# Splitting the first one-hot table's load and high/low split into two parts, and reordering the start-up work

A Trainium2 kernel in raw Bass, reviewed for correctness before it was run.

## The reference

~~~python
import numpy as np
import jax
import jax.numpy as jnp
def _softmax(x, axis=-1):
    return jax.nn.softmax(x, axis=axis)
def _gelu(x):
    return jax.nn.gelu(x, approximate=True)
def _silu(x):
    return jax.nn.silu(x)
def _sigmoid(x):
    return jax.nn.sigmoid(x)
def _layernorm(x, axis=-1, eps=1e-05):
    m = jnp.mean(x, axis=axis, keepdims=True)
    v = jnp.var(x, axis=axis, keepdims=True)
    return (x - m) / jnp.sqrt(v + eps)
def _scatter_add(tgt, idx, src, axis=0):
    return tgt.at[idx].add(src)
def _segment_sum(src, seg, n):
    return jax.ops.segment_sum(src, seg, n)
kernel_name = 'mk_dlrm_tower_d1_rec_r8_40f16d'
def setup_inputs(seed: int=0):
    np.random.seed(seed)
    _w = jnp.asarray
    def _rec_inputs():
        import jax
        import jax.numpy as jnp
        _tk = jax.random.key(seed)
        ids = jnp.stack([jax.random.randint(jax.random.fold_in(_tk, 200 + f), (512,), 0, v, jnp.int32) for f, v in enumerate([1000, 12500, 1250, 1000, 125000, 1250, 12500, 1000, 1000, 1250, 1250, 12500, 1250, 1000, 12500, 1250, 1250, 1000, 12500, 1000, 1250, 1250, 12500, 1250, 12500, 12500])], axis=1)
        tbl_0 = 0.05 * jax.random.normal(jax.random.fold_in(_tk, 500 + 0), (1000, 128), jnp.float32)
        tbl_1 = 0.05 * jax.random.normal(jax.random.fold_in(_tk, 500 + 1), (12500, 128), jnp.float32)
        tbl_2 = 0.05 * jax.random.normal(jax.random.fold_in(_tk, 500 + 2), (1250, 128), jnp.float32)
        tbl_3 = 0.05 * jax.random.normal(jax.random.fold_in(_tk, 500 + 3), (1000, 128), jnp.float32)
        tbl_4 = 0.05 * jax.random.normal(jax.random.fold_in(_tk, 500 + 4), (125000, 128), jnp.float32)
        tbl_5 = 0.05 * jax.random.normal(jax.random.fold_in(_tk, 500 + 5), (1250, 128), jnp.float32)
        tbl_6 = 0.05 * jax.random.normal(jax.random.fold_in(_tk, 500 + 6), (12500, 128), jnp.float32)
        tbl_7 = 0.05 * jax.random.normal(jax.random.fold_in(_tk, 500 + 7), (1000, 128), jnp.float32)
        tbl_8 = 0.05 * jax.random.normal(jax.random.fold_in(_tk, 500 + 8), (1000, 128), jnp.float32)
        tbl_9 = 0.05 * jax.random.normal(jax.random.fold_in(_tk, 500 + 9), (1250, 128), jnp.float32)
        tbl_10 = 0.05 * jax.random.normal(jax.random.fold_in(_tk, 500 + 10), (1250, 128), jnp.float32)
        tbl_11 = 0.05 * jax.random.normal(jax.random.fold_in(_tk, 500 + 11), (12500, 128), jnp.float32)
        tbl_12 = 0.05 * jax.random.normal(jax.random.fold_in(_tk, 500 + 12), (1250, 128), jnp.float32)
        tbl_13 = 0.05 * jax.random.normal(jax.random.fold_in(_tk, 500 + 13), (1000, 128), jnp.float32)
        tbl_14 = 0.05 * jax.random.normal(jax.random.fold_in(_tk, 500 + 14), (12500, 128), jnp.float32)
        tbl_15 = 0.05 * jax.random.normal(jax.random.fold_in(_tk, 500 + 15), (1250, 128), jnp.float32)
        tbl_16 = 0.05 * jax.random.normal(jax.random.fold_in(_tk, 500 + 16), (1250, 128), jnp.float32)
        tbl_17 = 0.05 * jax.random.normal(jax.random.fold_in(_tk, 500 + 17), (1000, 128), jnp.float32)
        tbl_18 = 0.05 * jax.random.normal(jax.random.fold_in(_tk, 500 + 18), (12500, 128), jnp.float32)
        tbl_19 = 0.05 * jax.random.normal(jax.random.fold_in(_tk, 500 + 19), (1000, 128), jnp.float32)
        tbl_20 = 0.05 * jax.random.normal(jax.random.fold_in(_tk, 500 + 20), (1250, 128), jnp.float32)
        tbl_21 = 0.05 * jax.random.normal(jax.random.fold_in(_tk, 500 + 21), (1250, 128), jnp.float32)
        tbl_22 = 0.05 * jax.random.normal(jax.random.fold_in(_tk, 500 + 22), (12500, 128), jnp.float32)
        tbl_23 = 0.05 * jax.random.normal(jax.random.fold_in(_tk, 500 + 23), (1250, 128), jnp.float32)
        tbl_24 = 0.05 * jax.random.normal(jax.random.fold_in(_tk, 500 + 24), (12500, 128), jnp.float32)
        tbl_25 = 0.05 * jax.random.normal(jax.random.fold_in(_tk, 500 + 25), (12500, 128), jnp.float32)
        _rk = jax.random.fold_in(_tk, 7)
        r_dense_output = -0.000520686 + 1.00062 * jax.random.normal(jax.random.fold_in(_rk, 101), (512, 128), jnp.float32)
        W_top1 = 0.0405887 * jax.random.normal(jax.random.fold_in(_tk, 801), (607, 512), jnp.float32)
        W_top2 = 0.0441942 * jax.random.normal(jax.random.fold_in(_tk, 802), (512, 256), jnp.float32)
        W_top3 = 0.0625 * jax.random.normal(jax.random.fold_in(_tk, 803), (256, 1), jnp.float32)
        b_top1 = jnp.zeros((512,), jnp.float32)
        b_top2 = jnp.zeros((256,), jnp.float32)
        return (r_dense_output, ids, tbl_0, tbl_1, tbl_2, tbl_3, tbl_4, tbl_5, tbl_6, tbl_7, tbl_8, tbl_9, tbl_10, tbl_11, tbl_12, tbl_13, tbl_14, tbl_15, tbl_16, tbl_17, tbl_18, tbl_19, tbl_20, tbl_21, tbl_22, tbl_23, tbl_24, tbl_25, W_top1, b_top1, W_top2, b_top2, W_top3)
    r_dense_output, ids, tbl_0, tbl_1, tbl_2, tbl_3, tbl_4, tbl_5, tbl_6, tbl_7, tbl_8, tbl_9, tbl_10, tbl_11, tbl_12, tbl_13, tbl_14, tbl_15, tbl_16, tbl_17, tbl_18, tbl_19, tbl_20, tbl_21, tbl_22, tbl_23, tbl_24, tbl_25, W_top1, b_top1, W_top2, b_top2, W_top3 = _rec_inputs()
    def _L0_rec_setup():
        import jax, jax.numpy as jnp
        import numpy as np
        B, NUM_SPARSE, D = (2048, 26, 128)
        key = jax.random.key(seed)
        k1, k2 = jax.random.split(key)
        dense_output = jax.random.normal(k1, (B, D), dtype=jnp.float32)
        embeddings = jax.random.normal(k2, (B, NUM_SPARSE, D), dtype=jnp.float32)
        return {'dense_output': dense_output, 'embeddings': embeddings}
    _L0_rec_all = _L0_rec_setup()
    _L0_rec_in = {k: v for k, v in _L0_rec_all.items() if k in ()}
    del _L0_rec_all
    return {'r_dense_output': r_dense_output, 'ids': ids, 'tbl_0': tbl_0, 'tbl_1': tbl_1, 'tbl_2': tbl_2, 'tbl_3': tbl_3, 'tbl_4': tbl_4, 'tbl_5': tbl_5, 'tbl_6': tbl_6, 'tbl_7': tbl_7, 'tbl_8': tbl_8, 'tbl_9': tbl_9, 'tbl_10': tbl_10, 'tbl_11': tbl_11, 'tbl_12': tbl_12, 'tbl_13': tbl_13, 'tbl_14': tbl_14, 'tbl_15': tbl_15, 'tbl_16': tbl_16, 'tbl_17': tbl_17, 'tbl_18': tbl_18, 'tbl_19': tbl_19, 'tbl_20': tbl_20, 'tbl_21': tbl_21, 'tbl_22': tbl_22, 'tbl_23': tbl_23, 'tbl_24': tbl_24, 'tbl_25': tbl_25, 'W_top1': W_top1, 'b_top1': b_top1, 'W_top2': W_top2, 'b_top2': b_top2, 'W_top3': W_top3}
def reference(r_dense_output, ids, tbl_0, tbl_1, tbl_2, tbl_3, tbl_4, tbl_5, tbl_6, tbl_7, tbl_8, tbl_9, tbl_10, tbl_11, tbl_12, tbl_13, tbl_14, tbl_15, tbl_16, tbl_17, tbl_18, tbl_19, tbl_20, tbl_21, tbl_22, tbl_23, tbl_24, tbl_25, W_top1, b_top1, W_top2, b_top2, W_top3):
    import jax
    import jax.numpy as jnp
    def _L0_rec_ref(dense_output, embeddings):
        import jax, jax.numpy as jnp
        import numpy as np
        B, NUM_SPARSE, D = (2048, 26, 128)
        combined = jnp.concatenate([dense_output[:, None, :], embeddings], axis=1)
        interactions = jnp.einsum('bfd,bgd->bfg', combined, combined)
        F = combined.shape[1]
        iu, ju = jnp.triu_indices(F, k=1)
        interactions_flat = interactions[:, iu, ju]
        return jnp.concatenate([dense_output, interactions_flat], axis=1)
    e = jnp.stack([tbl_0[ids[:, 0]], tbl_1[ids[:, 1]], tbl_2[ids[:, 2]], tbl_3[ids[:, 3]], tbl_4[ids[:, 4]], tbl_5[ids[:, 5]], tbl_6[ids[:, 6]], tbl_7[ids[:, 7]], tbl_8[ids[:, 8]], tbl_9[ids[:, 9]], tbl_10[ids[:, 10]], tbl_11[ids[:, 11]], tbl_12[ids[:, 12]], tbl_13[ids[:, 13]], tbl_14[ids[:, 14]], tbl_15[ids[:, 15]], tbl_16[ids[:, 16]], tbl_17[ids[:, 17]], tbl_18[ids[:, 18]], tbl_19[ids[:, 19]], tbl_20[ids[:, 20]], tbl_21[ids[:, 21]], tbl_22[ids[:, 22]], tbl_23[ids[:, 23]], tbl_24[ids[:, 24]], tbl_25[ids[:, 25]]], axis=1)
    z = _L0_rec_ref(r_dense_output, e)
    z = z.reshape(z.shape[0], -1)
    h = jnp.concatenate([z, r_dense_output], axis=1)
    h = jnp.maximum(h @ W_top1 + b_top1, 0.0)
    h = jnp.maximum(h @ W_top2 + b_top2, 0.0)
    y = h @ W_top3
    return y
_drawn_inputs = setup_inputs
def setup_inputs(seed=0):
    import zlib
    import numpy as np
    out = dict(_drawn_inputs(seed))
    spreads = {'b_top1': (0.0, 0.1), 'b_top2': (0.0, 0.1)}
    factors = {}
    for name, (base, spread) in spreads.items():
        noise = np.random.default_rng([zlib.crc32(name.encode()), seed]).standard_normal(out[name].shape)
        drawn = base * np.exp(spread * noise) if base else spread * noise
        out[name] = jnp.asarray(drawn.astype(out[name].dtype))
    for name, factor in factors.items():
        out[name] = (out[name] * factor).astype(out[name].dtype)
    return out
~~~

## The kernel before

This version passed the check below.

~~~python
from contextlib import ExitStack
import concourse.bass as bass
from concourse import mybir
F32 = mybir.dt.float32
F32R = mybir.dt.float32r
BF16 = mybir.dt.bfloat16
I32 = mybir.dt.int32
ALU = mybir.AluOpType
ACT = mybir.ActivationFunctionType
P = 128
D = 128
BATCH = 512
TILES = BATCH // P
ROWS = [1000, 12500, 1250, 1000, 125000, 1250, 12500, 1000, 1000, 1250, 1250, 12500, 1250, 1000, 12500, 1250, 1250,
        1000, 12500, 1000, 1250, 1250, 12500, 1250, 12500, 12500]
TABLES = len(ROWS)
SLOTS = 32
USED = TABLES + 1
H1, H2 = 512, 256
HOT_FROM = [(0, 0), (3, 0), (7, 0), (8, 0), (13, 0), (17, 0), (19, 0), (2, 0)]
ONEHOT = [f for f, _ in HOT_FROM]
FROM = [t * P for _, t in HOT_FROM]
NHOT = len(ONEHOT)
ORDER = ONEHOT + [f for f in range(TABLES) if f not in ONEHOT]
HOT_IN = [sum(first <= t for _, first in HOT_FROM) for t in range(TILES)]
TP = 125
DEPTH = [ROWS[f] // TP for f in ONEHOT]
DEPTHS = (8, 10)
MAXDEPTH = max(DEPTHS)
BY_SCALAR = 1
HOT_BEFORE = [sum(d - BY_SCALAR for d in DEPTH[:j]) for j in range(NHOT + 1)]
SLOT_FEATURE = [0] + [1 + f for f in ORDER]
QUAD = 4
ROW_UNITS = [[range(q, min(q + QUAD, TABLES)) for q in range(HOT_IN[t], TABLES, QUAD)] for t in range(TILES)]
GROUPS = P // QUAD
CHUNK = 8
CHUNKS = GROUPS // CHUNK
PITCH = 128
GCOLS = USED - 1
PAIRS = USED * (USED - 1) // 2
KT = 3
KP = PAIRS // KT
GRAM_BANK_TILE = TILES - 2
WARM_UP = 16
RAW_RING, SPLIT_RING, IDS_RING, HOT_RING, X_RING = 3, 2, 3, 6, 4
def packed_blocks():
    half, b = 14, 7
    blocks = [((g0, 1, ng), (f0, 0, nf)) for g0, ng, f0, nf in
              [(half, USED - half, 0, half), (b, b, 0, b), (3 * b, USED - 3 * b, half, b)]]
    for r in range(1, b):
        m = sum(1 for i in range(4) if i * b + r < USED)
        blocks.append(((r, b, m), (0, b, r)))
    return blocks
def packed_pairs():
    return [(g0 + i * gs, f0 + i * fs + j)
            for (g0, gs, ng), (f0, fs, nf) in packed_blocks() for i in range(ng) for j in range(nf)]
def schedule():
    rows = [[("rows", t, u) for u in range(len(ROW_UNITS[t]))] for t in range(TILES)]
    early = rows[0] + rows[1]
    steps = [("hot", 0, 0)]
    for j in range(1, NHOT):
        steps += [("hot", j, 0), early[j - 1]]
    steps.insert(-2, early[NHOT - 1])
    steps += early[NHOT:]
    late = 3
    for step in ("gram 0", "gram 1", "pairs 0", "turn 1", "l1 0", "pairs 1", "rows 2", "l2 0", "gram 2",
                 "turn 2", "l1 1", "l3 0", "pairs 2", rows[3][:late], "l1 2", rows[3][late:], "gram 3", "turn 3",
                 "l2 1", "l2 2", "l3 1", "pairs 3", "l1 3", "l3 2", "l2 3", "l3 3"):
        if isinstance(step, list):
            steps += step
            continue
        kind, t = step.split()
        steps += rows[int(t)] if kind == "rows" else [(kind, int(t), 0)]
        if step == "gram 0":
            steps.append(("turn", 0, 0))
    return steps
STEPS = schedule()
X_UNITS = [s for s in STEPS if s[0] in ("hot", "rows", "pairs")]
X_INDEX = {s: n for n, s in enumerate(X_UNITS)}
def banks():
    at, n = [], 0
    for kind, _, _ in STEPS:
        if kind == "gram":
            n = 0
        elif kind in ("hot", "rows", "pairs"):
            at.append(n % X_RING)
            n += 1
    return at
X_BANK = banks()
BY_VECTOR = [s[0] == "pairs" or (s[0] == "rows" and s[1] >= 2 and s[2] % 2 == 1) for s in X_UNITS]
def copies(n, by_vector):
    return BY_VECTOR[:n].count(by_vector)
def products_before(step):
    return len([s for s in STEPS[:STEPS.index(step)] if s[0] == "gram"])
def units_for(t):
    before = STEPS[:STEPS.index(("gram", t, 0))]
    return 1 + max(n for n, s in enumerate(X_UNITS) if s in before and
                   (s[0] == "hot" or s[:2] == ("rows", t) or X_BANK[n] >= 2))
def build(nc, gather_ids, hot_ids, consts, tables, dense_t, w_dense, w_dense2, w_pairs, b1, w2, b2, w3, out):
    with ExitStack() as ctx:
        def sb(name, shape, dt=F32):
            return ctx.enter_context(nc.sbuf_tensor(name, shape, dt))
        def psum(name, shape, dt=F32):
            return ctx.enter_context(nc.psum_tensor(name, shape, dt))
        def sem(name):
            return ctx.enter_context(nc.semaphore(name))
        idx = sb("idx", [P, TILES, TABLES], I32)
        ident_s = sb("ident", [P, P])
        ident = ident_s[:]
        numbers = sb("numbers", [TP, 4 * MAXDEPTH])
        row_number, minus_row_number = [
            {d: numbers[:, (i + s) * MAXDEPTH:(i + s + 1) * MAXDEPTH] for i, d in enumerate(DEPTHS)} for s in (0, 2)]
        rows = sb("rows", [P, TILES, TABLES - HOT_IN[0], D])
        raw = sb("raw", [TP, RAW_RING, MAXDEPTH, D])
        hi = sb("hi", [TP, SPLIT_RING, MAXDEPTH, D], F32R)
        lo = sb("lo", [TP, SPLIT_RING, MAXDEPTH, D], F32R)
        ids_b = sb("ids_b", [TP, IDS_RING, BATCH], I32)
        hot = sb("hot", [TP, HOT_RING, BATCH], F32R)
        hot_s = sb("hot_s", [TP, 2, BY_SCALAR, BATCH], F32R)
        distance = sb("distance", [TP, BATCH])
        zeros = sb("zeros", [P, BATCH // 2])
        dense = sb("dense", [P, BATCH])
        x_t = sb("x_t", [P, BATCH, SLOTS])
        prod = sb("prod", [P, 2, GCOLS, GROUPS])
        PW = 4 * 7 * (SLOTS + 1)
        prod_b = sb("prod_b", [P, PW])
        packed = sb("packed", [P, 2, PAIRS])
        z_t = sb("z_t", [P, 2, KT, P])
        wd = sb("wd", [P, H1])
        wd2 = sb("wd2", [P, H1])
        wds = sb("wds", [P, H1])
        wp = sb("wp", [P, KT, H1])
        w2s = sb("w2s", [P, H1 // P, H2])
        w3s = sb("w3s", [P, H2 // P])
        b2s = sb("b2s", [P, H2 // P])
        h1 = sb("h1", [P, 2, H1])
        h2 = sb("h2", [P, 2, H2])
        y = sb("y", [1, BATCH])
        ps_g = [psum(f"ps_g{i}", [P, CHUNK, PITCH]) for i in range(2)]
        ps_x = [psum(f"ps_x{i}", [P, BATCH])[:] for i in range(2)]
        ps_x += [ps_g[0][:, i * (CHUNK // 2):(i + 1) * (CHUNK // 2), :].rearrange("p c n -> p (c n)") for i in range(2)]
        ps_l23 = psum("ps_l23", [P, 512])
        ps_l1 = psum("ps_l1", [P, H1])
        ps_l23 = [ps_x[2] if t == GRAM_BANK_TILE else ps_l23[:] for t in range(TILES)]
        idx_in = sem("idx_in")
        numbers_in = sem("numbers_in")
        ident_in = sem("ident_in")
        raw_in = [sem(f"raw_in{i}") for i in range(RAW_RING)]
        ids_in = [sem(f"ids_in{i}") for i in range(IDS_RING)]
        dense_in = sem("dense_in")
        wd_in = sem("wd_in")
        wp_in = sem("wp_in")
        w2_in = sem("w2_in")
        rows_in = [[sem(f"rows_in{t}_{u}") for u in range(len(ROW_UNITS[t]))] for t in range(TILES)]
        pad_set = sem("pad_set")
        dense_set = sem("dense_set")
        ones_set = sem("ones_set")
        wd_summed = sem("wd_summed")
        hi_ready = sem("hi_ready")
        lo_ready = sem("lo_ready")
        hot_ready = sem("hot_ready")
        hot_used = sem("hot_used")
        hot_s_ready = sem("hot_s_ready")
        distance_ready = sem("distance_ready")
        zeros_set = sem("zeros_set")
        x_ready = sem("x_ready")
        x_copied = {False: sem("x_copied_by_scalar"), True: sem("x_copied_by_vector")}
        gram_ready = sem("gram_ready")
        gram_copied = sem("gram_copied")
        turned = sem("turned")
        pairs_packed = sem("pairs_packed")
        l1_ready = sem("l1_ready")
        h1_ready = sem("h1_ready")
        l2_ready = sem("l2_ready")
        h2_ready = sem("h2_ready")
        l3_ready = sem("l3_ready")
        y_ready = sem("y_ready")
        out_done = sem("out_done")
        def x_places(unit):
            kind, a, u = unit
            bank = ps_x[X_BANK[X_INDEX[unit]]]
            if kind == "hot":
                return x_t[:, FROM[a]:, 1 + a], bank[:, FROM[a]:]
            g = ROW_UNITS[a][u]
            return (x_t[:, a * P:(a + 1) * P, 1 + g[0]:1 + g[-1] + 1],
                    bank[:, 0:len(g) * P].rearrange("d (s b) -> d b s", b=P))
        NBLOCKS = len(packed_blocks())
        block = ctx.enter_context(nc.Block())
        @block.sync
        def _(sp):
            sp.dma_start(idx[:], gather_ids).then_inc(idx_in, 16)
            for j in range(NHOT):
                if j >= RAW_RING:
                    sp.wait_ge(lo_ready, j - RAW_RING + 1)
                sp.dma_start(raw[:, j % RAW_RING, 0:DEPTH[j], :],
                             tables[ONEHOT[j]].rearrange("(p k) d -> p k d", p=TP)).then_inc(raw_in[j % RAW_RING], 16)
                if j >= IDS_RING:
                    sp.wait_ge(hot_ready, HOT_BEFORE[j - IDS_RING + 1])
                    sp.wait_ge(hot_s_ready, BY_SCALAR * (j - IDS_RING + 1))
                sp.dma_start(ids_b[:, j % IDS_RING, :],
                             hot_ids[j:j + 1, :].to_broadcast([TP, BATCH])).then_inc(ids_in[j % IDS_RING], 16)
                if j == 0:
                    sp.dma_start(numbers[:], consts[0:TP, P:]).then_inc(numbers_in, 16)
                if j == 1:
                    sp.dma_start(ident_s[:], consts[:, 0:P]).then_inc(ident_in, 16)
                    sp.dma_start(dense[:], dense_t).then_inc(dense_in, 16)
                if j == NHOT - 1:
                    sp.dma_start(wd[:], w_dense).then_inc(wd_in, 16)
                    sp.dma_start(wd2[:], w_dense2).then_inc(wd_in, 16)
                    sp.dma_start(wp[0:KP, :, :], w_pairs.rearrange("(k p) n -> p k n", p=KP)).then_inc(wp_in, 16)
                    sp.dma_start(wp[KP:KP + 1, KT - 1, :], b1).then_inc(wp_in, 16)
                    sp.dma_start(w2s[:], w2.rearrange("(k p) n -> p k n", p=P)).then_inc(w2_in, 16)
                    sp.dma_start(w3s[:], w3).then_inc(w2_in, 16)
                    sp.dma_start(b2s[:], b2).then_inc(w2_in, 16)
            sp.wait_ge(y_ready, TILES)
            sp.dma_start(out, y[:]).then_inc(out_done, 16)
            sp.wait_ge(out_done, 16)
        @block.gpsimd
        def _(pool):
            pool.wait_ge(idx_in, 16)
            for t in range(TILES):
                for u, unit in enumerate(ROW_UNITS[t]):
                    for g in unit:
                        pool.indirect_dma_start(rows[:, t, g - HOT_IN[0], :], None, tables[ORDER[g]],
                                                bass.IndirectOffsetOnAxis(idx[:, t, g:g + 1], 0)
                                                ).then_inc(rows_in[t][u], 16)
        @block.tensor
        def _(pe):
            def x_bank(unit):
                n = X_INDEX[unit]
                grams = products_before(unit)
                if X_BANK[n] >= 2 and grams:
                    pe.wait_ge(gram_copied, QUAD * CHUNKS * grams)
                if X_BANK[n] in X_BANK[:n]:
                    m = max(m for m in range(n) if X_BANK[m] == X_BANK[n])
                    pe.wait_ge(x_copied[BY_VECTOR[m]], copies(m + 1, BY_VECTOR[m]))
                return ps_x[X_BANK[n]]
            def hot_rows(j):
                bank = x_bank(("hot", j, 0))
                pe.wait_ge(hi_ready, j + 1)
                pe.wait_ge(lo_ready, j + 1)
                for k in range(DEPTH[j]):
                    n, ks = HOT_BEFORE[j] + k, k - (DEPTH[j] - BY_SCALAR)
                    if ks < 0:
                        pe.wait_ge(hot_ready, n + 1)
                        one_hot = hot[:, n % HOT_RING, :]
                    else:
                        pe.wait_ge(hot_s_ready, BY_SCALAR * j + ks + 1)
                        one_hot = hot_s[:, j % 2, ks, :]
                    pe.matmul(bank[:, FROM[j]:], hi[:, j % SPLIT_RING, k, :], one_hot[:, FROM[j]:],
                              start=(k == 0), stop=False)
                    last = pe.matmul(bank[:, FROM[j]:], lo[:, j % SPLIT_RING, k, :], one_hot[:, FROM[j]:],
                                     start=False, stop=(k == DEPTH[j] - 1))
                    if ks < 0:
                        last.then_inc(hot_used, 1)
                last.then_inc(x_ready, 1)
            def gathered_rows(t, u):
                bank = x_bank(("rows", t, u))
                pe.wait_ge(ident_in, 16)
                pe.wait_ge(rows_in[t][u], 16 * len(ROW_UNITS[t][u]))
                for i, g in enumerate(ROW_UNITS[t][u]):
                    last = pe.transpose(bank[:, i * P:(i + 1) * P], rows[:, t, g - HOT_IN[0], :], ident)
                last.then_inc(x_ready, 1)
            def gram(t):
                units = units_for(t)
                for by_vector in (False, True):
                    if copies(units, by_vector):
                        pe.wait_ge(x_copied[by_vector], copies(units, by_vector))
                if t == 0:
                    pe.wait_ge(pad_set, 1)
                    pe.wait_ge(dense_set, 1)
                x = x_t[:, t * P:(t + 1) * P, :].rearrange("d (i q) s -> d i q s", q=QUAD)
                for c in range(CHUNKS):
                    n = t * CHUNKS + c
                    if n >= 2:
                        pe.wait_ge(gram_copied, QUAD * (n - 1))
                    for i in range(CHUNK):
                        last = pe.matmul(ps_g[n % 2][:, i, 0:QUAD * GCOLS],
                                         x[:, c * CHUNK + i, :, :].rearrange("d q s -> d (q s)"),
                                         x[:, c * CHUNK + i, :, 1:USED], start=True, stop=True)
                    last.then_inc(gram_ready, 1)
            def turn_pairs(t):
                bank = x_bank(("pairs", t, 0))
                pe.wait_ge(pairs_packed, NBLOCKS * (t + 1))
                for k in range(KT):
                    last = pe.transpose(bank[0:KP, k * P:(k + 1) * P], packed[:, t % 2, k * KP:(k + 1) * KP], ident)
                last.then_inc(x_ready, 1)
            def layer1(t):
                if t == 0:
                    pe.wait_ge(wd_summed, 1)
                    pe.wait_ge(wp_in, 32)
                    pe.wait_ge(ones_set, 1)
                if t >= 1:
                    pe.wait_ge(h1_ready, t)
                for k in range(-1, KT):
                    if k == 0:
                        pe.wait_ge(x_copied[True], copies(X_INDEX[("pairs", t, 0)] + 1, True))
                    for n in range(H1 // P):
                        o, cols = ps_l1[:, n * P:(n + 1) * P], slice(n * P, (n + 1) * P)
                        if k < 0:
                            pe.matmul(o, wds[:, cols], dense[:, t * P:(t + 1) * P], start=(n == 0), stop=False,
                                      skip_group_check=True)
                        else:
                            kp = KP + (k == KT - 1)
                            last = pe.matmul(o, wp[0:kp, k, cols], z_t[0:kp, t % 2, k, :], start=False,
                                             stop=(k == KT - 1), skip_group_check=True)
                last.then_inc(l1_ready, 1)
            def layer2(t):
                if t == 0:
                    pe.wait_ge(w2_in, 48)
                elif t == GRAM_BANK_TILE:
                    pe.wait_ge(gram_copied, QUAD * (CHUNKS * TILES - 1))
                else:
                    pe.wait_ge(y_ready, t - 1 if t - 1 == GRAM_BANK_TILE else t)
                pe.wait_ge(h1_ready, t + 1)
                for n in range(H2 // P):
                    for k in range(H1 // P):
                        last = pe.matmul(ps_l23[t][:, n * P:(n + 1) * P], w2s[:, k, n * P:(n + 1) * P],
                                         h1[:, t % 2, k * P:(k + 1) * P], start=(k == 0), stop=(k == H1 // P - 1))
                last.then_inc(l2_ready, 1)
            def layer3(t):
                pe.wait_ge(h2_ready, (H2 // P) * (t + 1))
                for k in range(H2 // P):
                    last = pe.matmul(ps_l23[t][0:1, 384:384 + P], w3s[:, k:k + 1], h2[:, t % 2, k * P:(k + 1) * P],
                                     start=(k == 0), stop=(k == H2 // P - 1))
                last.then_inc(l3_ready, 1)
            pe.wait_ge(zeros_set, 1)
            for _ in range(WARM_UP):
                pe.matmul(ps_l1[:], zeros[:].bitcast(BF16)[:, 0:P], zeros[:].bitcast(BF16), start=True, stop=True)
            for kind, a, u in STEPS:
                if kind == "hot":
                    hot_rows(a)
                elif kind == "rows":
                    gathered_rows(a, u)
                elif kind != "turn":
                    {"gram": gram, "pairs": turn_pairs, "l1": layer1, "l2": layer2, "l3": layer3}[kind](a)
        @block.scalar
        def _(act):
            def high_part(j):
                act.wait_ge(raw_in[j % RAW_RING], 16 * (j // RAW_RING + 1))
                if j >= SPLIT_RING:
                    act.wait_ge(x_ready, X_INDEX[("hot", j - SPLIT_RING, 0)] + 1)
                act.activation(hi[:, j % SPLIT_RING, 0:DEPTH[j], :], raw[:, j % RAW_RING, 0:DEPTH[j], :],
                               ACT.Copy).then_inc(hi_ready, 1)
            def one_hot(j):
                act.wait_ge(ids_in[j % IDS_RING], 16 * (j // IDS_RING + 1))
                if j == 0:
                    act.wait_ge(numbers_in, 16)
                for ks in range(BY_SCALAR):
                    k = DEPTH[j] - BY_SCALAR + ks
                    n = BY_SCALAR * j + ks
                    if n >= 1:
                        act.wait_ge(hot_s_ready, n)
                    act.activation(distance[:, FROM[j]:], ids_b[:, j % IDS_RING, FROM[j]:], ACT.Abs,
                                   bias=minus_row_number[DEPTH[j]][:, k:k + 1]).then_inc(distance_ready, 1)
                    act.wait_ge(distance_ready, n + 1)
                    act.activation(hot_s[:, j % 2, ks, FROM[j]:], distance[:, FROM[j]:], ACT.Relu, bias=1.0,
                                   scale=-2.0).then_inc(hot_s_ready, 1)
            def copy_x(unit):
                n = X_INDEX[unit]
                if BY_VECTOR[n]:
                    return
                act.wait_ge(x_ready, n + 1)
                to, bank = x_places(unit)
                act.activation(to, bank, ACT.Copy).then_inc(x_copied[False], 1)
            def copy_gram(t):
                if t >= 2:
                    act.wait_ge(turned, t - 1)
                for c in range(CHUNKS):
                    n = t * CHUNKS + c
                    act.wait_ge(gram_ready, n + 1)
                    for q in range(QUAD):
                        p = slice(q * SLOTS, (q + 1) * SLOTS)
                        act.activation(prod[p, t % 2, :, c * CHUNK:(c + 1) * CHUNK].rearrange("p g i -> p i g"),
                                       ps_g[n % 2][p, :, q * GCOLS:(q + 1) * GCOLS], ACT.Copy
                                       ).then_inc(gram_copied, 1)
            def relu1(t):
                act.wait_ge(l1_ready, t + 1)
                if t >= 2:
                    act.wait_ge(l2_ready, t - 1)
                act.activation(h1[:, t % 2, :], ps_l1[:], ACT.Relu).then_inc(h1_ready, 1)
            def relu2(t):
                act.wait_ge(l2_ready, t + 1)
                if t == 0:
                    act.wait_ge(w2_in, 48)
                if t >= 2:
                    act.wait_ge(l3_ready, t - 1)
                for n in range(H2 // P):
                    act.activation(h2[:, t % 2, n * P:(n + 1) * P], ps_l23[t][:, n * P:(n + 1) * P], ACT.Relu,
                                   bias=b2s[:, n:n + 1]).then_inc(h2_ready, 1)
            high_part(0)
            one_hot(0)
            high_part(1)
            one_hot(1)
            for step in STEPS:
                kind, a, u = step
                if kind in ("hot", "rows"):
                    copy_x(step)
                    if kind == "hot" and a + 2 < NHOT:
                        high_part(a + 2)
                        one_hot(a + 2)
                elif kind == "gram":
                    copy_gram(a)
                elif kind == "l1":
                    relu1(a)
                elif kind == "l2":
                    relu2(a)
        @block.vector
        def _(dve):
            def low_part(j):
                dve.wait_ge(hi_ready, j + 1)
                dve.tensor_tensor(lo[:, j % SPLIT_RING, 0:DEPTH[j], :], raw[:, j % RAW_RING, 0:DEPTH[j], :],
                                  hi[:, j % SPLIT_RING, 0:DEPTH[j], :].bitcast(F32),
                                  ALU.subtract).then_inc(lo_ready, 1)
            def one_hot(j):
                dve.wait_ge(ids_in[j % IDS_RING], 16 * (j // IDS_RING + 1))
                for k in range(DEPTH[j] - BY_SCALAR):
                    n = HOT_BEFORE[j] + k
                    if n >= HOT_RING:
                        dve.wait_ge(hot_used, n - HOT_RING + 1)
                    dve.tensor_scalar(hot[:, n % HOT_RING, FROM[j]:], ids_b[:, j % IDS_RING, FROM[j]:],
                                      row_number[DEPTH[j]][:, k:k + 1], None,
                                      ALU.is_equal).then_inc(hot_ready, 1)
            def turn_gram(t):
                dve.wait_ge(gram_copied, QUAD * CHUNKS * (t + 1))
                if t >= 1:
                    dve.wait_ge(pairs_packed, NBLOCKS * t)
                dve.transpose(prod_b[:, 0:GCOLS * SLOTS], prod[:, t % 2, :, :].rearrange("p g i -> p (g i)")
                              ).then_inc(turned, 1)
                dve.wait_ge(turned, t + 1)
                if t >= 2:
                    dve.wait_ge(x_ready, X_INDEX[("pairs", t - 2, 0)] + 1)
                at = 0
                for (g0, gs, ng), (f0, fs, nf) in packed_blocks():
                    step = gs * SLOTS + fs
                    first = (g0 - 1) * SLOTS + f0
                    base = first // step * step if step > SLOTS else first - first % SLOTS
                    v = prod_b[:, base:base + ng * step].rearrange("p (m s) -> p m s", s=step)
                    o = packed[:, t % 2, at:at + ng * nf].rearrange("p (m s) -> p m s", s=nf)
                    dve.tensor_copy(o, v[:, :, first - base:first - base + nf]).then_inc(pairs_packed, 1)
                    at += ng * nf
            def copy_z(t):
                n = X_INDEX[("pairs", t, 0)]
                dve.wait_ge(x_ready, n + 1)
                if t >= 2:
                    dve.wait_ge(l1_ready, t - 1)
                dve.tensor_copy(z_t[0:KP, t % 2, :, :],
                                ps_x[X_BANK[n]][0:KP, 0:KT * P].rearrange("p (k b) -> p k b", b=P)
                                ).then_inc(x_copied[True], 1)
            def copy_y(t):
                dve.wait_ge(l3_ready, t + 1)
                dve.tensor_copy(y[:, t * P:(t + 1) * P], ps_l23[t][0:1, 384:384 + P]).then_inc(y_ready, 1)
            def copy_x(unit):
                n = X_INDEX[unit]
                if not BY_VECTOR[n]:
                    return
                dve.wait_ge(x_ready, n + 1)
                to, bank = x_places(unit)
                dve.tensor_copy(to, bank).then_inc(x_copied[True], 1)
            dve.memset(zeros[:], 0.0).then_inc(zeros_set, 1)
            dve.memset(z_t[96:P, :, KT - 1, :], 1.0).then_inc(ones_set, 1)
            dve.memset(x_t[:, :, USED:SLOTS], 0.0).then_inc(pad_set, 1)
            dve.wait_ge(numbers_in, 16)
            dve.wait_ge(ones_set, 1)
            for j in range(NHOT):
                low_part(j)
                one_hot(j)
                if j == 0:
                    dve.wait_ge(dense_in, 16)
                    dve.tensor_copy(x_t[:, :, 0].rearrange("d (t i q) -> d t i q", t=TILES, q=QUAD),
                                    dense[:].rearrange("d (t q i) -> d t i q", t=TILES, q=QUAD)
                                    ).then_inc(dense_set, 1)
            dve.wait_ge(wd_in, 32)
            dve.tensor_tensor(wds[:], wd[:], wd2[:], ALU.add).then_inc(wd_summed, 1)
            for step in STEPS:
                kind, a, _ = step
                if kind in ("hot", "rows"):
                    copy_x(step)
                elif kind == "turn":
                    turn_gram(a)
                elif kind == "pairs":
                    copy_z(a)
                elif kind == "l3":
                    copy_y(a)
def kernel(**inputs):
    import numpy as np
    import concourse.bacc as bacc
    from concourse import mybir as mb
    from concourse.bass_utils import run_bass_kernel_spmd as run
    nc = bacc.Bacc("TRN2", target_bir_lowering=False, num_devices=1)
    ids = np.ascontiguousarray(inputs["ids"])
    w1 = np.ascontiguousarray(inputs["W_top1"])
    number = {}
    for f in range(USED):
        for g in range(f + 1, USED):
            number[f, g] = D + len(number)
    order = [number[tuple(sorted((SLOT_FEATURE[g], SLOT_FEATURE[f])))] for g, f in packed_pairs()]
    consts = np.zeros((P, P + 4 * MAXDEPTH), np.float32)
    consts[:, 0:P] = np.eye(P, dtype=np.float32)
    for i, depth in enumerate(DEPTHS):
        for p in range(TP):
            for k in range(depth):
                consts[p, P + i * MAXDEPTH + k] = p * depth + k
                consts[p, P + (i + 2) * MAXDEPTH + k] = -(p * depth + k)
    placed = ids.reshape(TILES, QUAD, GROUPS, TABLES).transpose(0, 2, 1, 3).reshape(BATCH, TABLES)
    data = {
        "gather_ids": placed[:, ORDER].reshape(TILES, P, TABLES).transpose(1, 0, 2),
        "hot_ids": placed[:, ONEHOT].T,
        "consts": consts,
        "dense_t": np.asarray(inputs["r_dense_output"]).T,
        "w_dense": w1[0:D],
        "w_dense2": w1[D + PAIRS:],
        "w_pairs": w1[order],
        "b1": np.asarray(inputs["b_top1"]).reshape(1, H1),
        "w2": inputs["W_top2"],
        "b2": np.asarray(inputs["b_top2"]).reshape(H2 // P, P).T,
        "w3": np.asarray(inputs["W_top3"]).reshape(H2 // P, P).T,
    }
    for f in range(TABLES):
        data[f"tbl_{f}"] = inputs[f"tbl_{f}"]
    arrays, ap = {}, {}
    for name, a in data.items():
        a = np.ascontiguousarray(a)
        arrays[f"in_{name}"] = a
        ap[name] = nc.dram_tensor(f"in_{name}", a.shape, mb.dt.from_np(a.dtype), kind="ExternalInput").ap()
    o = nc.dram_tensor("out_0", (1, BATCH), mb.dt.float32, kind="ExternalOutput").ap()
    build(nc, ap["gather_ids"], ap["hot_ids"], ap["consts"], [ap[f"tbl_{f}"] for f in range(TABLES)], ap["dense_t"],
          ap["w_dense"], ap["w_dense2"], ap["w_pairs"], ap["b1"], ap["w2"], ap["b2"], ap["w3"], o)
    r = run(nc, [arrays], core_ids=[0])
    return r.results[0]["out_0"].reshape(BATCH, 1)
~~~

## The change

The change shortens the start-up path before the first one-hot matmul. Table 0 is loaded, split into `hi` and `lo`, and consumed by the tensor engine in two halves listed in `PARTS`, so work on the first half can begin while the second is still arriving. The ids and row numbers are fetched before the table, vector one-hots are interleaved with the two `low_part` calls, and the ones memset and the dense copy move behind the one-hot loop. The warm-up shrinks from 16 to 11 matmuls to match the earlier start.

~~~diff
--- before.py
+++ after.py
@@ -26,8 +26,10 @@
 TP = 125
 DEPTH = [ROWS[f] // TP for f in ONEHOT]
 DEPTHS = (8, 10)
 MAXDEPTH = max(DEPTHS)
+PARTS = [[(0, d // 2), (d // 2, d)] if j == 0 else [(0, d)] for j, d in enumerate(DEPTH)]
+PARTS_BEFORE = [sum(len(p) for p in PARTS[:j]) for j in range(NHOT + 1)]
 BY_SCALAR = 1
 HOT_BEFORE = [sum(d - BY_SCALAR for d in DEPTH[:j]) for j in range(NHOT + 1)]
 SLOT_FEATURE = [0] + [1 + f for f in ORDER]
 QUAD = 4
@@ -40,9 +42,9 @@
 PAIRS = USED * (USED - 1) // 2
 KT = 3
 KP = PAIRS // KT
 GRAM_BANK_TILE = TILES - 2
-WARM_UP = 16
+WARM_UP = 11
 RAW_RING, SPLIT_RING, IDS_RING, HOT_RING, X_RING = 3, 2, 3, 6, 4
 def packed_blocks():
     half, b = 14, 7
     blocks = [((g0, 1, ng), (f0, 0, nf)) for g0, ng, f0, nf in
@@ -183,25 +185,34 @@
                 return x_t[:, FROM[a]:, 1 + a], bank[:, FROM[a]:]
             g = ROW_UNITS[a][u]
             return (x_t[:, a * P:(a + 1) * P, 1 + g[0]:1 + g[-1] + 1],
                     bank[:, 0:len(g) * P].rearrange("d (s b) -> d b s", b=P))
+        def raw_parts(j, i):
+            return 16 * (sum(len(PARTS[m]) for m in range(j % RAW_RING, j, RAW_RING)) + i + 1)
         NBLOCKS = len(packed_blocks())
         block = ctx.enter_context(nc.Block())
         @block.sync
         def _(sp):
             sp.dma_start(idx[:], gather_ids).then_inc(idx_in, 16)
-            for j in range(NHOT):
+            def load_table(j):
                 if j >= RAW_RING:
-                    sp.wait_ge(lo_ready, j - RAW_RING + 1)
-                sp.dma_start(raw[:, j % RAW_RING, 0:DEPTH[j], :],
-                             tables[ONEHOT[j]].rearrange("(p k) d -> p k d", p=TP)).then_inc(raw_in[j % RAW_RING], 16)
+                    sp.wait_ge(lo_ready, PARTS_BEFORE[j - RAW_RING + 1])
+                for a, b in PARTS[j]:
+                    sp.dma_start(raw[:, j % RAW_RING, a:b, :],
+                                 tables[ONEHOT[j]].rearrange("(p k) d -> p k d", p=TP)[:, a:b, :]
+                                 ).then_inc(raw_in[j % RAW_RING], 16)
+            def load_ids(j):
                 if j >= IDS_RING:
                     sp.wait_ge(hot_ready, HOT_BEFORE[j - IDS_RING + 1])
                     sp.wait_ge(hot_s_ready, BY_SCALAR * (j - IDS_RING + 1))
                 sp.dma_start(ids_b[:, j % IDS_RING, :],
                              hot_ids[j:j + 1, :].to_broadcast([TP, BATCH])).then_inc(ids_in[j % IDS_RING], 16)
-                if j == 0:
-                    sp.dma_start(numbers[:], consts[0:TP, P:]).then_inc(numbers_in, 16)
+            load_ids(0)
+            sp.dma_start(numbers[:], consts[0:TP, P:]).then_inc(numbers_in, 16)
+            load_table(0)
+            for j in range(1, NHOT):
+                load_table(j)
+                load_ids(j)
                 if j == 1:
                     sp.dma_start(ident_s[:], consts[:, 0:P]).then_inc(ident_in, 16)
                     sp.dma_start(dense[:], dense_t).then_inc(dense_in, 16)
                 if j == NHOT - 1:
@@ -236,11 +247,13 @@
                     pe.wait_ge(x_copied[BY_VECTOR[m]], copies(m + 1, BY_VECTOR[m]))
                 return ps_x[X_BANK[n]]
             def hot_rows(j):
                 bank = x_bank(("hot", j, 0))
-                pe.wait_ge(hi_ready, j + 1)
-                pe.wait_ge(lo_ready, j + 1)
                 for k in range(DEPTH[j]):
+                    for i, (a, b) in enumerate(PARTS[j]):
+                        if k == a:
+                            pe.wait_ge(hi_ready, PARTS_BEFORE[j] + i + 1)
+                            pe.wait_ge(lo_ready, PARTS_BEFORE[j] + i + 1)
                     n, ks = HOT_BEFORE[j] + k, k - (DEPTH[j] - BY_SCALAR)
                     if ks < 0:
                         pe.wait_ge(hot_ready, n + 1)
                         one_hot = hot[:, n % HOT_RING, :]
@@ -336,13 +349,14 @@
                     {"gram": gram, "pairs": turn_pairs, "l1": layer1, "l2": layer2, "l3": layer3}[kind](a)
         @block.scalar
         def _(act):
             def high_part(j):
-                act.wait_ge(raw_in[j % RAW_RING], 16 * (j // RAW_RING + 1))
                 if j >= SPLIT_RING:
                     act.wait_ge(x_ready, X_INDEX[("hot", j - SPLIT_RING, 0)] + 1)
-                act.activation(hi[:, j % SPLIT_RING, 0:DEPTH[j], :], raw[:, j % RAW_RING, 0:DEPTH[j], :],
-                               ACT.Copy).then_inc(hi_ready, 1)
+                for i, (a, b) in enumerate(PARTS[j]):
+                    act.wait_ge(raw_in[j % RAW_RING], raw_parts(j, i))
+                    act.activation(hi[:, j % SPLIT_RING, a:b, :], raw[:, j % RAW_RING, a:b, :],
+                                   ACT.Copy).then_inc(hi_ready, 1)
             def one_hot(j):
                 act.wait_ge(ids_in[j % IDS_RING], 16 * (j // IDS_RING + 1))
                 if j == 0:
                     act.wait_ge(numbers_in, 16)
@@ -406,16 +420,16 @@
                 elif kind == "l2":
                     relu2(a)
         @block.vector
         def _(dve):
-            def low_part(j):
-                dve.wait_ge(hi_ready, j + 1)
-                dve.tensor_tensor(lo[:, j % SPLIT_RING, 0:DEPTH[j], :], raw[:, j % RAW_RING, 0:DEPTH[j], :],
-                                  hi[:, j % SPLIT_RING, 0:DEPTH[j], :].bitcast(F32),
-                                  ALU.subtract).then_inc(lo_ready, 1)
-            def one_hot(j):
+            def low_part(j, i):
+                a, b = PARTS[j][i]
+                dve.wait_ge(hi_ready, PARTS_BEFORE[j] + i + 1)
+                dve.tensor_tensor(lo[:, j % SPLIT_RING, a:b, :], raw[:, j % RAW_RING, a:b, :],
+                                  hi[:, j % SPLIT_RING, a:b, :].bitcast(F32), ALU.subtract).then_inc(lo_ready, 1)
+            def one_hot(j, a, b):
                 dve.wait_ge(ids_in[j % IDS_RING], 16 * (j // IDS_RING + 1))
-                for k in range(DEPTH[j] - BY_SCALAR):
+                for k in range(a, b):
                     n = HOT_BEFORE[j] + k
                     if n >= HOT_RING:
                         dve.wait_ge(hot_used, n - HOT_RING + 1)
                     dve.tensor_scalar(hot[:, n % HOT_RING, FROM[j]:], ids_b[:, j % IDS_RING, FROM[j]:],
@@ -441,8 +455,10 @@
                     at += ng * nf
             def copy_z(t):
                 n = X_INDEX[("pairs", t, 0)]
                 dve.wait_ge(x_ready, n + 1)
+                if t == 0:
+                    dve.wait_ge(ones_set, 1)
                 if t >= 2:
                     dve.wait_ge(l1_ready, t - 1)
                 dve.tensor_copy(z_t[0:KP, t % 2, :, :],
                                 ps_x[X_BANK[n]][0:KP, 0:KT * P].rearrange("p (k b) -> p k b", b=P)
@@ -457,20 +473,22 @@
                 dve.wait_ge(x_ready, n + 1)
                 to, bank = x_places(unit)
                 dve.tensor_copy(to, bank).then_inc(x_copied[True], 1)
             dve.memset(zeros[:], 0.0).then_inc(zeros_set, 1)
-            dve.memset(z_t[96:P, :, KT - 1, :], 1.0).then_inc(ones_set, 1)
             dve.memset(x_t[:, :, USED:SLOTS], 0.0).then_inc(pad_set, 1)
             dve.wait_ge(numbers_in, 16)
-            dve.wait_ge(ones_set, 1)
-            for j in range(NHOT):
-                low_part(j)
-                one_hot(j)
-                if j == 0:
-                    dve.wait_ge(dense_in, 16)
-                    dve.tensor_copy(x_t[:, :, 0].rearrange("d (t i q) -> d t i q", t=TILES, q=QUAD),
-                                    dense[:].rearrange("d (t q i) -> d t i q", t=TILES, q=QUAD)
-                                    ).then_inc(dense_set, 1)
+            one_hot(0, 0, 3)
+            low_part(0, 0)
+            one_hot(0, 3, 4)
+            low_part(0, 1)
+            one_hot(0, 4, DEPTH[0] - BY_SCALAR)
+            for j in range(1, NHOT):
+                low_part(j, 0)
+                one_hot(j, 0, DEPTH[j] - BY_SCALAR)
+            dve.memset(z_t[96:P, :, KT - 1, :], 1.0).then_inc(ones_set, 1)
+            dve.wait_ge(dense_in, 16)
+            dve.tensor_copy(x_t[:, :, 0].rearrange("d (t i q) -> d t i q", t=TILES, q=QUAD),
+                            dense[:].rearrange("d (t q i) -> d t i q", t=TILES, q=QUAD)).then_inc(dense_set, 1)
             dve.wait_ge(wd_in, 32)
             dve.tensor_tensor(wds[:], wd[:], wd2[:], ALU.add).then_inc(wd_summed, 1)
             for step in STEPS:
                 kind, a, _ = step
~~~

## The check

The check is the build for the chip, then a run in the instruction-level simulator with its race detector on. The run must end, and the outputs must be finite and agree with the reference within bounds. The ways it can end:

A. it passes
B. a data race: two accesses to the same memory (SBUF, PSUM or DRAM) that nothing orders, a PSUM bank conflict among them
C. a semaphore race: a wait that different increments can meet, or an increment or clear that is not ordered with a wait and can change what the wait sees
D. deadlock or hang: instructions wait on each other for ever, whether the build finds the cycle, the simulator stops, or the run times out
E. NaN or inf turns up in an output or on the way
F. wrong values: finite, but they differ from the reference by more than the check allows
G. a read of memory that was never written or still holds another tile's data, or an access out of bounds
H. the build refuses the kernel: no space, an operand or instruction that the hardware rules do not allow, or a check of the builder such as low-precision accumulation
I. the chip stops the program with an error

## The review, before the run

**Counts.** `DEPTH` is 8 for seven tables and 10 for the last. `PARTS[0]` is `[(0,4),(4,8)]`, the others have one part, and `PARTS_BEFORE` is 0,2,3,4,5,6,7,8,9.

**`hi_ready`, `lo_ready`.** Table 0 raises each to 2, table 1 to 3. PE waits for 1 at k=0 and 2 at k=4, then for 3 at table 1. `load_table(3)` waits for `lo_ready` 2, so both halves of raw slot 0 have been read. Safe.

**Ring reuse.** `high_part` still waits for `x_ready` of table j-2 before any part is written. That covers `hi` directly, `lo` through `hi_ready`, and `hot_s` because `one_hot` follows on ACT. Safe.

**`hot` ring.** Table 0 fills n=0..6 over ranges 0–3, 3–4 and 4–7. Only n=6 waits, for `hot_used` 1. PE can give that after part 0 and `hot_ready` 1, so there is no cycle. For table 1, n=13 needs `hot_used` 8; PE reaches it at its k=0, after `lo_ready` 3, which DVE has already produced. Safe.

**Moved memset of ones.** `z_t[96:P, :, KT - 1, :]` overlaps `copy_z` on partitions 96–116. `copy_z(0)` now waits for `ones_set`, and later copies follow it on the same engine. PE's layer 1 also waits for `ones_set`, so bias row 117 is written. Safe.

**Moved dense copy.** It writes only slot 0 of `x_t`; concurrent ACT copies write other slots. Gram 0 waits for `dense_set`, and no PE step before gram 0 needs DVE's `STEPS` loop. Safe.

**DMA order on SP.** Ids and numbers have their own semaphores. The waits in `load_table` and `load_ids` keep their old relation to earlier tables. No deadlock found.

**Shapes and numerics.** The halves are plain slices `[:, a:b, :]` on both sides. Splitting a copy and a subtract elementwise changes no value, and the PE accumulation order is unchanged.

**`raw_in[0]`, the least trusted place.** `load_table(0)` starts two DMAs back to back, both with `.then_inc(raw_in[j % RAW_RING], 16)`, and nothing waits between them. ACT then waits on that semaphore twice: `act.wait_ge(raw_in[j % RAW_RING], raw_parts(j, i))` gives 16 for part 0 and 32 for part 1.

The 32 is sound because it is the total. The 16 is not: it is an intermediate value with 32 increments outstanding, and the second DMA's can help to meet it.

The Trainium skill's page "DMA: Bandwidth & Descriptors" says a DMA's 16 increments come from engines that finish independently. It also says DMAs from one issuing engine do not complete in FIFO order, and it asks for one semaphore per in-flight slot.

The shape makes it worse. With 125 partitions, that page's rule picks k=5, so the sequencer posts 11 increments at once for each DMA. The two together give 22, which already passes 16 with no data landed. ACT would then copy `raw[:, 0, 0:4, :]` before it is filled.

The old code had one raw DMA in flight per slot, since `lo_ready` gated reuse. Every other semaphore fed by several concurrent DMAs (`wd_in`, `wp_in`, `w2_in`, each `rows_in`) is waited on only at its full total. This wait is the one exception.

Later waits on slot 0 (48 for table 3, 64 for table 6) are totals at that point, since `load_table(3)` is gated by `lo_ready` 2.

What remains open is whether the detector treats two DMAs of one SP queue as ordered. If it does, nothing else found here fails. If it does not, it should report the wait as one that different increments can satisfy. A plain data race on `raw` or a read of unwritten bytes would be the same fault under another name.

Chances: A 17%, B 6%, C 71%, D 1%, E 1%, F 1%, G 2%, H 1%, I 0%.

Forecast: C

## The result

The version failed with a semaphore race.

~~~text
SemaphoreRace: Activation (I-987) waits for semaphore $103 raw_in0 >= 16, which can be met by SP (I-55) (incremented it to 16) and also by SP (I-56) (incremented it to 32): on hardware the wait may pass after either.
~~~

## The repair

A later version passed the same check. Against the failing version:

~~~diff
--- before.py
+++ after.py
@@ -147,7 +147,7 @@
         idx_in = sem("idx_in")
         numbers_in = sem("numbers_in")
         ident_in = sem("ident_in")
-        raw_in = [sem(f"raw_in{i}") for i in range(RAW_RING)]
+        raw_in = [[sem(f"raw_in{r}_{i}") for i in range(max(len(p) for p in PARTS[r::RAW_RING]))] for r in range(RAW_RING)]
         ids_in = [sem(f"ids_in{i}") for i in range(IDS_RING)]
         dense_in = sem("dense_in")
         wd_in = sem("wd_in")
@@ -186,8 +186,6 @@
             g = ROW_UNITS[a][u]
             return (x_t[:, a * P:(a + 1) * P, 1 + g[0]:1 + g[-1] + 1],
                     bank[:, 0:len(g) * P].rearrange("d (s b) -> d b s", b=P))
-        def raw_parts(j, i):
-            return 16 * (sum(len(PARTS[m]) for m in range(j % RAW_RING, j, RAW_RING)) + i + 1)
         NBLOCKS = len(packed_blocks())
         block = ctx.enter_context(nc.Block())
         @block.sync
@@ -196,10 +194,10 @@
             def load_table(j):
                 if j >= RAW_RING:
                     sp.wait_ge(lo_ready, PARTS_BEFORE[j - RAW_RING + 1])
-                for a, b in PARTS[j]:
+                for i, (a, b) in enumerate(PARTS[j]):
                     sp.dma_start(raw[:, j % RAW_RING, a:b, :],
                                  tables[ONEHOT[j]].rearrange("(p k) d -> p k d", p=TP)[:, a:b, :]
-                                 ).then_inc(raw_in[j % RAW_RING], 16)
+                                 ).then_inc(raw_in[j % RAW_RING][i], 16)
             def load_ids(j):
                 if j >= IDS_RING:
                     sp.wait_ge(hot_ready, HOT_BEFORE[j - IDS_RING + 1])
@@ -353,7 +351,8 @@
                 if j >= SPLIT_RING:
                     act.wait_ge(x_ready, X_INDEX[("hot", j - SPLIT_RING, 0)] + 1)
                 for i, (a, b) in enumerate(PARTS[j]):
-                    act.wait_ge(raw_in[j % RAW_RING], raw_parts(j, i))
+                    act.wait_ge(raw_in[j % RAW_RING][i], 16 * len([m for m in range(j % RAW_RING, j + 1, RAW_RING)
+                                                                     if i < len(PARTS[m])]))
                     act.activation(hi[:, j % SPLIT_RING, a:b, :], raw[:, j % RAW_RING, a:b, :],
                                    ACT.Copy).then_inc(hi_ready, 1)
             def one_hot(j):
~~~

## Which parts matter

Each of these was run through the same check:

- the repair without its part at lines 189 to 190 (from `def raw_parts(j, i):`) of the failing version: passed the check

## Why

**The lines.** In `load_table(j)` the loop `for a, b in PARTS[j]:` starts one DMA per part. Every part ends in `.then_inc(raw_in[j % RAW_RING], 16)`. `PARTS[0]` is `[(0, 4), (4, 8)]`, so table 0 puts two DMAs in flight on one semaphore, with no wait between them on SP. ACT then waits in `high_part` with `act.wait_ge(raw_in[j % RAW_RING], raw_parts(j, i))`.

**The numbers.** For ring slot 0, `raw_parts` gives these values:

- table 0, part 0: 16
- table 0, part 1: 32
- table 3: 48
- table 6: 64

Only one wait on slot 0 asks for 16, so Activation I-987 is the wait before the copy of `raw[:, 0, 0:4, :]`. The first two increments of that semaphore come from the two halves of table 0, so SP I-55 is the first half and SP I-56 the second.

**How the message arises.** The wait means "the first half has landed", but the semaphore only counts. Both DMAs may be outstanding when ACT waits, and nothing makes the first's increments all land before the second's begin. The second DMA's increments can therefore help to meet `>= 16` before the first half is complete. The detector names these two increments.

The other three values are sound. At 32 the value is the total of everything issued so far. `load_table(3)` waits for `lo_ready` 2, and `load_table(6)` waits for `lo_ready` 5, so the older loads of the slot have been consumed before a new increment can start. The earlier kernel had one raw DMA in flight per slot, gated the same way, and passed.

**The repair.** Three places do the work together.

- The declaration makes `raw_in` a list of semaphores per slot. Slot 0 gets two, because table 0 has two parts; slots 1 and 2 get one each.
- `load_table` increments `raw_in[j % RAW_RING][i]`, so each part has its own count.
- `high_part` waits on that same semaphore for 16 times the number of tables so far in the slot that have a part `i`.

Part 0 of slot 0 is now awaited at 16, 32 and 48 for tables 0, 3 and 6. Part 1 is awaited once, at 16. When the wait for 16 on part 0 is pending, only the first half of table 0 can raise that semaphore. Table 3's load raises it next, and that load waits for `lo_ready` 2, which needs ACT to have passed both waits for table 0. This cures the fault itself: the wait now implies that those bytes have landed.

**What has nothing to do with it.** Deleting `raw_parts` is tidying, since the repair without that part passed. The rest of the change stays in the repaired version, which passed. That includes `WARM_UP = 11`, the earlier ids load, the interleaved one-hots, the later ones memset and dense copy, and the split copies and subtracts.

**Not settled.** The three working parts were not run one by one. Another cure would be to keep one semaphore and wait for 32 before either half. It would give up the overlap the split was made for, and it was not run. The failing run also does not show what values `hi` and `lo` would have held.

## On a chip

Yes, it could do harm: by the Trainium skill's page "DMA: Bandwidth & Descriptors", an HWDGE DMA whose 125-partition patterns run on 5 engines has 11 increments posted at once, so two such DMAs reach 22 and can pass the wait for 16 before any data has landed. ACT would then copy bytes of `raw` that have not arrived, and `low_part`, which waits only on `hi_ready`, could read them too. This rests on that page and the code; no chip run is shown.

## The review in hindsight

The review was right in both cause and letter. The deciding step was to treat 16 on `raw_in[0]` as "an intermediate value with 32 increments outstanding", after noting that `load_table(0)` starts two DMAs with no wait between them.

Comparing that wait with `wd_in`, `wp_in`, `w2_in` and `rows_in`, all awaited at their full totals, showed it to be the exception. The k=5 arithmetic added a way for the early pass to happen without any data.

One argument was thin. For the later waits it says "48 for table 3, 64 for table 6" are totals because "`load_table(3)` is gated by `lo_ready` 2". That gate keeps table 3's load out of the wait for 32. The wait for 48 rests on the gate of `load_table(6)`, `lo_ready` 5 from `PARTS_BEFORE[4]`, and 64 is the sum of all the increments the semaphore gets. The conclusion still holds.

It left open whether the detector orders two DMAs of one SP queue. The message answers that: it does not treat the two increments as ordered.

## What to carry to other kernels

When a change splits one DMA into several, look at every wait on its semaphore. With more than one DMA in flight, a wait below the full total does not say which transfer landed, even when one engine issued them all in order. Give each part that is awaited separately its own semaphore, or wait only for the total. Where a semaphore is reused round a ring, check that each new DMA is held back until the earlier waits have passed, or at least until the increments they count have landed.
